# A change to a kernel

A Trainium2 kernel in raw Bass. Each change is traced through the code before it is run; then its result is given, and at the end why.

## The inputs

From the reference program:

~~~python
kernel_name = 'mk_xattn_seq_d4_seqx_r4_14c2b4'
~~~

The reference program's inputs, by name, type and shape:

~~~text
x: float32 [8, 256, 512]
ctx_2048: float32 [8, 256, 512]
mask_BxS2_ik0: int32 [8, 256]
L0_xattn_ln1_w: float32 [512]
L0_xattn_ln1_b: float32 [512]
L0_xattn_ln2_w: float32 [512]
L0_xattn_ln2_b: float32 [512]
L0_xattn_maa_x: float32 [512]
L0_xattn_maa_w1: float32 [512, 160]
L0_xattn_maa_w2: float32 [5, 32, 512]
L0_xattn_maa_stack: float32 [1, 5, 512]
L0_xattn_time_decay: float32 [512]
L0_xattn_td_w1: float32 [512, 64]
L0_xattn_td_w2: float32 [64, 512]
L0_xattn_u: float32 [32, 16, 1]
L0_xattn_Wr: float32 [512, 512]
L0_xattn_Wk: float32 [512, 512]
L0_xattn_Wv: float32 [512, 512]
L0_xattn_Wg: float32 [512, 512]
L0_xattn_Wo: float32 [512, 512]
L0_xattn_gn_w: float32 [512]
L0_xattn_gn_b: float32 [512]
L0_xattn_ffn_maa_k: float32 [512]
L0_xattn_ffn_maa_r: float32 [512]
L0_xattn_Wfk: float32 [512, 512]
L0_xattn_Wfr: float32 [512, 512]
L0_xattn_Wfv: float32 [512, 512]
L1_xattn_q_w: float32 [512, 512]
L1_xattn_q_b: float32 [512]
L1_xattn_kv_w: float32 [512, 1024]
L1_xattn_kv_b: float32 [1024]
L1_xattn_out_w: float32 [512, 512]
L1_xattn_out_b: float32 [512]
L1_xattn_postnorm_w: float32 [512]
L1_xattn_mlp_w1: float32 [512, 2048]
L1_xattn_mlp_b1: float32 [2048]
L1_xattn_mlp_w2: float32 [2048, 512]
L1_xattn_mlp_b2: float32 [512]
L2_xattn_ln1_w: float32 [512]
L2_xattn_ln1_b: float32 [512]
L2_xattn_ln2_w: float32 [512]
L2_xattn_ln2_b: float32 [512]
L2_xattn_maa_x: float32 [512]
L2_xattn_maa_w1: float32 [512, 160]
L2_xattn_maa_w2: float32 [5, 32, 512]
L2_xattn_maa_stack: float32 [5, 512]
L2_xattn_time_decay: float32 [512]
L2_xattn_decay_w1: float32 [512, 64]
L2_xattn_decay_w2: float32 [64, 512]
L2_xattn_faaaa: float32 [32, 16]
L2_xattn_Wr: float32 [512, 512]
L2_xattn_Wk: float32 [512, 512]
L2_xattn_Wv: float32 [512, 512]
L2_xattn_Wg: float32 [512, 512]
L2_xattn_Wo: float32 [512, 512]
L2_xattn_gn_w: float32 [512]
L2_xattn_gn_b: float32 [512]
L2_xattn_ffn_maa_k: float32 [512]
L2_xattn_ffn_maa_r: float32 [512]
L2_xattn_ffn_Wk: float32 [512, 512]
L2_xattn_ffn_Wr: float32 [512, 512]
L2_xattn_ffn_Wv: float32 [512, 512]
L3_xattn_w_q: float32 [512, 512]
L3_xattn_w_k: float32 [512, 512]
L3_xattn_w_v: float32 [512, 512]
L3_xattn_w_o: float32 [512, 512]
L3_xattn_alpha: float32 []
~~~

## The kernel

This version passes the check below. Parts that the changes do not touch are left out, as marked.

~~~python
import numpy as np
from contextlib import ExitStack
import concourse.bass as bass
from concourse import mybir
F32 = mybir.dt.float32
F32R = mybir.dt.float32r
I32 = mybir.dt.int32
ALU = mybir.AluOpType
ACT = mybir.ActivationFunctionType
AX = mybir.AxisListType.X
P = 128
E = 512
NC = E // P
B = 8
T = 256
TT = T // P
S = 16
HT = P // S
DM = 32
# ... lines 20 to 24 left out
NPAR = 16
# ... lines 26 to 30 left out
MIXES = {A_XK: (0, 0, F_XT), A_XW: (1, 1, F_W1), A_XR: (3, 2, A_PK), A_XG: (4, 3, A_PD1), A_XV: (2, 4, A_PR)}
# ... lines 32 to 36 left out
def up_to(n, per, k):
    return n * per + k
def wait(eng, sem, value):
    if not (isinstance(value, int) and value <= 0):
        eng.wait_ge(sem, value)
def wait_apart(eng, s, sem, value):
    eng.wait_ge(sem, value)
    eng.nop().then_inc(s["parted"], 1)
# ... lines 45 to 48 left out
        tt = t if u is None else u * 2 + t
        self.first_t, self.t, self.parity = t, tt, t % 2
        self.wkv, self.behind = 0 <= t < B, in_step(t, C_OT)
        self.ahead, self.first = in_step(t, A_XK), in_step(t, F_XT)
# ... lines 53 to 55 left out
        made = [sum(in_step(i, j) for i in range(-2, t) for j in range(p, NJ, 2)) + B * layer * NJ // 2
                for p in range(2)]
# ... lines 58 to 61 left out
    def fills_before(self, j):
        return self.fills[j % 2] + sum(in_step(self.first_t, i) for i in range(j % 2, j, 2))
# ... lines 64 to 73 left out
def rwkv_layer(nc, layer, k, sems, w, x_src, x_dst):
    ident, stT, s0, selr, red, head8 = k["ident"], k["stT"], k["s0"], k["selr"], k["red"], k["head8"]
    tag = f"r{layer}_"
    with ExitStack() as ctx:
        def sb(name, shape, dt=F32):
            return ctx.enter_context(nc.sbuf_tensor(tag + name, shape, dt))
        wr, wk, wv, wg, wo = (sb(n, [P, NC, E]) for n in ("wr", "wk", "wv", "wg", "wo"))
        wfk, wfr, wfv = (sb(n, [P, NC, E]) for n in ("wfk", "wfr", "wfv"))
        w1 = sb("w1", [P, NC, 5 * DM])
        w2 = sb("w2", [P, E])
# ... lines 84 to 86 left out
        par = sb("par", [P, NPAR, NC])
        decay = [sb(f"decay{i}", [P, NC, T + 1]) for i in range(2)]
        kT = [sb(f"kT{i}", [P, NC, T]) for i in range(2)]
# ... lines 90 to 105 left out
        small = sb("small", [P, 384])
# ... lines 107 to 114 left out
        nhalf = k["nhalf"]
# ... lines 116 to 122 left out
        xs = x_src.rearrange("b (s p) e -> b p s e", p=P)
        xd = x_dst.rearrange("b (s p) e -> b p s e", p=P)
# ... lines 125 to 129 left out
        with nc.Block() as block:
# ... lines 131 to 159 left out
                def free(st, j):
                    wait(pe, s[f"free{j % 2}"], st.fills_before(j))
                    return job_of(st, j)
                def transposes_cm(dst, src):
                    for c in range(NC):
                        for tt in range(TT):
                            m = pe.transpose(dst[:, c, tt * P:(tt + 1) * P], src[:, tt, c * P:(c + 1) * P], ident[:, :])
                    return m
# ... lines 168 to 172 left out
                def product_cm(dst, wt, x):
                    for o in range(NC):
                        for c in range(NC):
                            m = pe.matmul(dst[:, o, :], wt[:, c, o * P:(o + 1) * P], x[:, c, :],
                                          start=(c == 0), stop=(c == NC - 1))
                    return m
                def product_tm(dst, wt, x):
                    for tt in range(TT):
                        for c in range(NC):
                            m = pe.matmul(dst[:, tt, :], x[:, c, tt * P:(tt + 1) * P], wt[:, c, :],
                                          start=(c == 0), stop=(c == NC - 1))
                    return m
# ... lines 185 to 286 left out
            def _(act):
                act.wait_ge(s["weights"], up_to(layer, 16 * 14, 16 * 14))
                act.wait_ge(s["zeros"], up_to(layer, 7, 7))
                def dense(st, j):
                    dt_, dc = job_of(st, j)
                    q = st.parity
                    def made():
                        act.wait_ge(s["dense"], st.job(j))
# ... lines 295 to 305 left out
                    elif j in (C_XT, F_XT):
# ... lines 307 to 311 left out
                        for c in range(NC):
                            m = act.activation(dst[:, c, 1:T + 1], dc[:, c, :], ACT.Identity,
                                               bias=par[:, lb, c:c + 1], scale=par[:, lw, c:c + 1])
# ... lines 315 to 372 left out
                def read_o(st, c):
                    act.wait_ge(s["reduced"], up_to(st.nb, NG, 4 * c + 4))
                    if st.behind and c == 0:
                        act.wait_ge(s["hvar"], up_to(st.nc, 1, 1))
                    act.activation(oP[:, c, :], O[c % 2][:, 0:T], ACT.Copy).then_inc(s["o_read"], 1)
                def body(st):
# ... lines 379 to 396 left out
                pipeline(act, layer, body)
            @block.gpsimd
            def _(pool):
                pool.memset(w2g[:, :], 0.0).then_inc(s["zeros"], 1)
                pool.memset(td2[:, :], 0.0).then_inc(s["zeros"], 1)
                pool.memset(th[:, :, :], 0.0).then_inc(s["zeros"], 1)
                pool.memset(thg[:, :], 0.0).then_inc(s["zeros"], 1)
                pool.memset(td[:, :], 0.0).then_inc(s["zeros"], 1)
                pool.memset(decay[0][:, :, 0:1], 0.0).then_inc(s["zeros"], 1)
                pool.memset(decay[1][:, :, 0:1], 0.0).then_inc(s["zeros"], 1)
# ... lines 407 to 413 stand in the diff
                        _, mv, vare, rstd = norms["2"]
                        wait_apart(pool, s, s["moments2"], up_to(st.nc, 2, 2))
                        inverse_root(s["rstd2"], mv[:, :, 1], vare, rstd, st.nc, 1.0)
                    elif j in MIXES:
                        turn = MIXES[j][1]
                        pool.wait_ge(s["shift_mixed"], up_to(st.na, 20, 4 * turn + 4))
                        m = cm((m0, m1)[turn % 2])
                        pool.tensor_tensor(m, m, ext[:, :, 1:T + 1], ALU.add).then_inc(s["mixed"], 1)
# ... lines 422 to 425 left out
                def scale_heads(st):
                    pool.wait_ge(s["hrs"], up_to(st.nc, ROOT_STEPS, ROOT_STEPS))
                    v = c1[:, :].rearrange("p (h j) -> p h j", j=S)
                    pool.tensor_tensor(v, v, hrs.unsqueeze(2).broadcast_to([P, TT * NC * HT, S]),
                                       ALU.mult).then_inc(s["gn_scaled"], 1)
                def wkv(st, g):
                    if g in ON_POOL:
                        c = g // 4
                        pool.wait_ge(s["scanned"], up_to(st.nb, NG, g + 1))
                        pool.tensor_tensor(state[g % 2][:, :, :], state[g % 2][:, :, :],
                                           rT[st.parity][:, c:c + 1, :].broadcast_to([P, 4, T]),
                                           ALU.mult).then_inc(s["rs_pool"], 1)
                def body(st):
                    for g in range(NG):
                        if st.wkv:
                            wkv(st, g)
                        if st.first and C_FK in SLOTS[g]:
                            _, mv, vare, rstd = norms["1"]
# ... lines 444 to 462 left out
            def _(dve):
                dve.wait_ge(s["weights"], up_to(layer, 16 * 14, 16 * 14))
                def moments(x, n, which):
                    stats, mv, _, rstd = norms[which]
# ... lines 467 to 471 left out
                def normalise(x, out, n, which):
                    stats, mv, _, rstd = norms[which]
# ... lines 474 to 500 left out
                    def made():
                        dve.wait_ge(s["dense"], st.job(j))
# ... lines 503 to 608 left out
                def body(st):
# ... lines 610 to 632 left out
                    if st.ahead:
                        dve.wait_ge(s[f"free{A_VT % 2}"], st.read(A_VT))
# ... lines 635 to 644 left out
    return up_to(st.nb, len(mine), mine.index(g) + 1)
NH = 16
DH = 32
KEYS = 2 * T
KT = KEYS // P
F = 2048
NF = F // P
# ... lines 652 to 659 stand in the diff
        def sb(name, shape, dt=F32):
            return ctx.enter_context(nc.sbuf_tensor("l_" + name, shape, dt))
        wq, wk, wv, wo = (sb(n, [P, NC, E]) for n in ("wq", "wk", "wv", "wo"))
        w1 = sb("w1", [P, NC, F])
        w2 = sb("w2", [P, NF, E])
        par = sb("par", [P, 4 * NC + NF])
        out_b = sb("out_b", [P, E])
        b2 = sb("b2", [P, E])
# ... lines 668 to 734 stand in the diff
                    def done(m):
                        m.then_inc(s["l_dense"], 1)
                    def transposes_cm(dst, src):
                        for c in range(NC):
                            for tt in range(TT):
# ... lines 740 to 786 stand in the diff
                            pe.matmul(V[tt][:, :], qz[:, c, hh, tt * P:(tt + 1) * P], kT[:, c, :],
                                      start=True, stop=True).then_inc(s["l_scores"], 1)
                    def turn(h):
                        pe.wait_ge(s["l_exp"], up_to(n, TT * NH, TT * (h + 1)))
                        _, dc = free(L_P + h)
                        for kt in range(KT):
                            for tt in range(TT):
                                m = pe.transpose(dc[:, kt, tt * P:(tt + 1) * P],
                                                 probs[h % 2][tt][:, kt * P:(kt + 1) * P], ident[:, :])
# ... lines 796 to 803 stand in the diff
                            pe.wait_ge(s["l_o_read"], up_to(n, NC, c - 1))
                        for kt in range(KT):
                            for hh in range(4):
                                h = 4 * c + hh
# ... lines 808 to 880 stand in the diff
                        _, dc = made(L_P + h)
                        if h >= 8:
                            act.wait_ge(s["l_values"], up_to(n, NC, h // 4 - 1))
                        done(act.activation(ring[:, h % 8, :, :], dc, ACT.Copy), L_P + h)
# ... lines 885 to 944 stand in the diff
                        dve.wait_ge(s["l_dense"], made_value(n, j))
# ... lines 946 to 1006 stand in the diff
    scale = float(E) ** -0.5
    with ExitStack() as ctx:
        def sb(name, shape, dt=F32):
            return ctx.enter_context(nc.sbuf_tensor("x_" + name, shape, dt))
        wq, wk, wv, wo = (sb(n, [P, NC, E]) for n in ("wq", "wk", "wv", "wo"))
        wkq = sb("wkq", [P, NC, E])
        wvo = sb("wvo", [P, NC, E])
        alpha = sb("alpha", [P, 1])
        ctok = sb("ctok", [P, TT, E])
        xtok = sb("xtok", [P, TT, E])
        cT = sb("cT", [P, NC, T])
        xT = sb("xT", [P, NC, T])
        kT = sb("kT", [P, NC, T])
        v = sb("v", [P, TT, E])
        probs = sb("probs", [P, TT, T])
        pT = sb("pT", [P, TT, T])
        y = sb("y", [P, TT, E])
        small = sb("small", [P, 32])
        top, neg, total, inv, gain = (small[:, 4 * i:4 * i + TT] for i in range(5))
        D = k["D"]
        dcm = [d[:, :, :].rearrange("p b (c t) -> p (b c) t", t=T) for d in D]
        cs = ctx_dram.rearrange("b (s p) e -> b p s e", p=P)
        xs = x_src.rearrange("b (s p) e -> b p s e", p=P)
        yd = out.rearrange("b (s p) e -> b p s e", p=P)
        def made_value(n, j):
            return up_to(n, 7, j + 1 + 4)
        def fills_before(n, j):
            return up_to(n, 4 - j % 2, j // 2 + 2)
        def batch_end(eng, n):
            eng.nop().then_inc(s["x_batch_done"], 1)
            wait_apart(eng, s, s["x_batch_done"], up_to(n, 4, 4))
        with nc.Block() as block:
# ... lines 1039 to 1051 left out
            def _(pe):
# ... lines 1053 to 1065 left out
                def batch(n):
                    def free(j):
                        pe.wait_ge(s[f"x_free{j % 2}"], fills_before(n, j))
                        return D[j % 2], dcm[j % 2]
                    def evacuated(j):
                        pe.wait_ge(s[f"x_free{j % 2}"], fills_before(n, j) + 1)
                    def done(m):
                        m.then_inc(s["x_dense"], 1)
# ... lines 1074 to 1119 left out
            def _(act):
# ... lines 1121 to 1125 left out
                def batch(n):
                    def made(j):
                        act.wait_ge(s["x_dense"], made_value(n, j))
                        return D[j % 2], dcm[j % 2]
                    def done(m, j):
                        m.then_inc(s[f"x_free{j % 2}"], 1)
# ... lines 1132 to 1139 left out
                    for tt in range(TT):
                        m = act.activation(probs[:, tt, :], dt_[:, tt, 0:T], ACT.Exp, bias=neg[:, tt:tt + 1],
                                           scale=scale, accum_out=total[:, tt:tt + 1])
# ... lines 1143 to 1150 left out
            def _(dve):
                dve.wait_ge(s["x_weights"], 16 * 5)
                def batch(n):
                    def made(j):
                        dve.wait_ge(s["x_dense"], made_value(n, j))
                        return D[j % 2], dcm[j % 2]
# ... lines 1157 to 1159 left out
                    dve.tensor_reduce(top, dt_[:, :, 0:T], AX, ALU.max).then_inc(s["x_top"], 1)
                    dve.wait_ge(s["x_top"], up_to(n, 1, 1))
                    dve.tensor_scalar(neg, top, -scale, None, ALU.mult).then_inc(s["x_neg"], 1)
                    dve.wait_ge(s["x_free0"], fills_before(n, X_S) + 1)
                    dve.reciprocal(inv, total).then_inc(s["x_inv"], 1)
                    dve.wait_ge(s["x_inv"], up_to(n, 1, 1))
                    dve.tensor_scalar(gain, inv, alpha[:, 0:1], None, ALU.mult).then_inc(s["x_gain"], 1)
# ... lines 1167 to 1169 left out
                    for tt in range(TT):
                        m = dve.scalar_tensor_tensor(out=y[:, tt, :], in0=dt_[:, tt, :], scalar=gain[:, tt:tt + 1],
                                                     in1=xtok[:, tt, :], op0=ALU.mult, op1=ALU.add)
                        m.then_inc(s["x_y"], 1)
                    dve.wait_ge(s["x_y"], up_to(n, 2, 2))
                    dve.nop().then_inc(s["x_free0"], 1)
                with dve.Fori(0, B) as n:
                    batch(n)
                    batch_end(dve, n)
RWKV_SEMS = """weights zeros step_done dense free0 free1 spread kv s0_in wrep scanned rs rs_pool reduced o_read
# ... lines 1180 to 1186 stand in the diff
def four_layers(nc, t, out):
    scratch = [nc.dram_tensor(f"x_after_{i}", [B, T, E], F32, kind="Internal").ap() for i in range(3)]
    with ExitStack() as ctx:
        def sb(name, shape, dt=F32):
            return ctx.enter_context(nc.sbuf_tensor(name, shape, dt))
        s = {n: ctx.enter_context(nc.semaphore("s_" + n)) for n in ["constants", "rounded", "parted"] + RWKV_SEMS + LATENT_SEMS + CROSS_SEMS}
# ... lines 1193 to 1199 stand in the diff
        )
        with nc.sbuf_tensor("sel", [P, S, P], F32) as sel, nc.Block() as block:
            @block.sync
            def _(sp):
                for dst, name in ((k["ident"], "c_ident"), (sel, "c_sel"), (k["red"], "c_red"), (k["head8"], "c_head8"),
                                  (k["stT"], "state_rows"), (k["s0"], "state_heads")):
                    sp.dma_start(dst[tuple([slice(None)] * len(dst.shape))], t[name]).then_inc(s["constants"], 16)
                sp.wait_ge(s["constants"], 16 * 6)
            @block.vector
            def _(dve):
                dve.memset(k["nhalf"][:, :], -0.5).then_inc(s["rounded"], 1)
# ... lines 1211 to 1271 left out
~~~

## The check

Each version is built for the chip and then run in the instruction-level simulator with its race detector on. The run must end, and the outputs must be finite and agree with the reference within bounds. A version can fail by a data race, a semaphore race, a deadlock, NaN or inf, wrong values, a read of memory that it has not written, or a refusal by the build. The simulator fills memory that was never written with NaN and refuses most reads of bytes that still belong to an earlier tile.

## Change 1, to the kernel above

~~~diff
--- before.py
+++ after.py
@@ -407,7 +407,7 @@
                 def inverse_root(ssem, var, tmp, out, n, scale):
                     pool.tensor_scalar(tmp, var, scale, EPS, ALU.mult, ALU.add).then_inc(ssem, 1)
                     pool.wait_ge(ssem, up_to(n, 2, 1))
-                    pool.tensor_tensor(out, tmp, nhalf[:, 0:tmp.shape[1]], ALU.pow).then_inc(ssem, 1)
+                    pool.tensor_tensor(out, tmp, nhalf[:, :], ALU.pow).then_inc(ssem, 1)
                 def dense(st, j):
                     q = st.parity
                     if j == C_WO:
@@ -652,8 +652,21 @@
 RMS_EPS = 1e-6
 MASKED = -3e38
 QB, KB, VB, PW, B1 = 0, NC, 2 * NC, 3 * NC, 4 * NC
-L_CT, L_XT, L_Q, L_K, L_V, L_P, L_RT, L_RB, L_OUT, L_NT, L_H, L_M2 = 0, 1, 2, 3, 5, 7, 23, 24, 25, 26, 27, 31
-NJ_L = 32
+L_Q, L_KX, L_VX, L_P = 0, 1, 2, 3
+L_CT, L_RT, L_KC, L_RB, L_KC2, L_OUT, L_VC, L_VC2, L_NT, L_XT = range(L_P + NH, L_P + NH + 10)
+L_H = L_XT + 1
+L_M2 = L_H + 4
+NJ_L = L_M2 + 1
+L_NEXT = (L_CT, L_KC, L_KC2, L_VC, L_VC2, L_XT)
+def in_latent(n, j):
+    if not isinstance(n, int):
+        return True
+    return n + 1 < B if j in L_NEXT else n >= 0
+def latent_jobs(n, j, buffers):
+    before = sum(i % 2 in buffers for i in L_NEXT) if not isinstance(n, int) or n >= 0 else 0
+    per = NJ_L // 2 * len(buffers)
+    own = sum(in_latent(n, i) for i in range(j) if i % 2 in buffers)
+    return (n * per if not isinstance(n, int) or n >= 0 else 0) + (before + own)
 def latent_layer(nc, k, s, w, ctx_dram, mask, x_src, x_dst):
     ident, nhalf = k["ident"], k["nhalf"]
     with ExitStack() as ctx:
@@ -668,67 +681,82 @@
         expand = sb("expand", [NH, E])
         ctok = sb("ctok", [P, TT, E])
         xtok = sb("xtok", [P, TT, E])
-        maski = sb("maski", [P, T], I32)
+        xnew = sb("xnew", [P, TT, E])
         maskb = sb("maskb", [P, KEYS])
+        maski = maskb[:, 0:T].bitcast(I32)
         hT = sb("hT", [P, NC, KEYS])
         qz = sb("qz", [P, NC, 4, T])
         kT = sb("kT", [P, NC, KEYS])
         v = sb("v", [P, KT, E])
         probs = [[sb(f"probs{i}{j}", [P, KEYS]) for j in range(TT)] for i in range(2)]
         ring = sb("ring", [P, 8, KT, T])
-        small = sb("small", [P, 256])
-        top = small[:, 0:TT * NH]
-        neg = small[:, 32:32 + TT * NH]
-        total = small[:, 64:64 + TT * NH]
-        inv = small[:, 96:96 + TT * NH]
-        squares = small[:, 128:130]
-        meane = small[:, 132:134]
-        rstd = small[:, 136:138]
-        invT = sb("invT", [NH, T])
+        small = sb("small", [P, 80])
+        top = small[:, 0:2 * TT]
+        neg = small[:, 4:4 + 2 * TT]
+        squares, meane, rstd = (small[:, o:o + TT] for o in (8, 10, 12))
+        total = small[:, 16:16 + TT * NH]
+        inv = small[:, 48:48 + TT * NH]
+        invT = probs[0][0][0:NH, 0:T]
         D, V, O = k["D"], k["V"], k["O"]
         dcm = [d[:, :, :].rearrange("p b (c t) -> p (b c) t", t=T) for d in D]
         hidden = ring[:, 0:4, :, :].rearrange("p a c t -> p (a c) t")
-        xb = ctok
-        aT = hT[:, :, 0:T]
+        cT, xT = hT[:, :, 0:T], hT[:, :, T:KEYS]
+        aT = xT
         attended = ring[:, 4, :, :].rearrange("p c t -> p (c t)").rearrange("p (s e) -> p s e", s=TT)
-        scratch = ring[:, 5, :, :].rearrange("p c t -> p (c t)").rearrange("p (s e) -> p s e", s=TT)
+        xb = scratch = ring[:, 5, :, :].rearrange("p c t -> p (c t)").rearrange("p (s e) -> p s e", s=TT)
         xn = ring[:, 6, :, :].rearrange("p c t -> p (c t)").rearrange("p (s e) -> p s e", s=TT)
         xnT = ring[:, 7, :, :]
         cs = ctx_dram.rearrange("b (s p) e -> b p s e", p=P)
         xs = x_src.rearrange("b (s p) e -> b p s e", p=P)
         xd = x_dst.rearrange("b (s p) e -> b p s e", p=P)
         def made_value(n, j):
-            return up_to(n, NJ_L, j + 1)
+            return latent_jobs(n, j, (0, 1)) + 1
         def fills_before(n, j):
-            return up_to(n, NJ_L // 2, j // 2)
+            return latent_jobs(n, j, (j % 2,))
+        def batches(eng, body):
+            body(-1)
+            with eng.Fori(0, B - 1) as n:
+                body(n)
+            body(B - 1)
         def batch_end(eng, n):
             eng.nop().then_inc(s["l_batch_done"], 1)
             wait_apart(eng, s, s["l_batch_done"], up_to(n, 5, 5))
         with nc.Block() as block:
             @block.sync
             def _(sp):
-                for dst, name in ((wq, "wq"), (wk, "wk"), (wv, "wv"), (wo, "wo"), (w1, "w1"), (w2, "w2")):
+                for dst, name in ((wk, "wk"), (wv, "wv"), (wq, "wq")):
                     sp.dma_start(dst[:, :, :], w[name].rearrange("(c p) n -> p c n", p=P)).then_inc(s["l_weights"], 16)
                 sp.dma_start(par[:, :], w["par"]).then_inc(s["l_weights"], 16)
-                sp.dma_start(expand[:, :], w["expand"]).then_inc(s["l_weights"], 16)
                 sp.dma_start(out_b[:, :], w["out_b"].partition_broadcast(P)).then_inc(s["l_weights"], 16)
                 sp.dma_start(b2[:, :], w["b2"].partition_broadcast(P)).then_inc(s["l_weights"], 16)
-                with sp.Fori(0, B) as n:
-                    sp.dma_start(ctok[:, :, :], cs[n]).then_inc(s["l_ctx"], 16)
-                    sp.dma_start(xtok[:, :, :], xs[n]).then_inc(s["l_x"], 16)
-                    sp.dma_start(maski[:, :], mask[n].partition_broadcast(P)).then_inc(s["l_mask"], 16)
+                sp.dma_start(ctok[:, :, :], cs[0]).then_inc(s["l_ctx"], 16)
+                sp.dma_start(xtok[:, :, :], xs[0]).then_inc(s["l_x"], 16)
+                sp.dma_start(maski, mask[0].partition_broadcast(P)).then_inc(s["l_mask"], 16)
+                sp.dma_start(wo[:, :, :], w["wo"].rearrange("(c p) n -> p c n", p=P)).then_inc(s["l_late_weights"], 16)
+                sp.dma_start(expand[:, :], w["expand"]).then_inc(s["l_late_weights"], 16)
+                for dst, name in ((w1, "w1"), (w2, "w2")):
+                    sp.dma_start(dst[:, :, :], w[name].rearrange("(c p) n -> p c n", p=P)).then_inc(s["l_late_weights"], 16)
+                def batch(n):
+                    if in_latent(n, L_CT):
+                        sp.dma_start(ctok[:, :, :], cs[n + 1]).then_inc(s["l_ctx"], 16)
+                        wait_apart(sp, s, s["l_masked"], up_to(n, TT * NH, TT * NH))
+                        sp.dma_start(maski, mask[n + 1].partition_broadcast(P)).then_inc(s["l_mask"], 16)
+                        wait_apart(sp, s, s["l_biased"], up_to(n, 1, 1))
+                        sp.dma_start(xtok[:, :, :], xs[n + 1]).then_inc(s["l_x"], 16)
+                    batch_end(sp, n)
                     wait_apart(sp, s, s["l_new"], up_to(n, 1, 1))
-                    sp.dma_start(xd[n], xtok[:, :, :]).then_inc(s["l_stored"], 16)
-                    sp.wait_ge(s["l_stored"], up_to(n, 16, 16))
-                    batch_end(sp, n)
+                    sp.dma_start(xd[n], xnew[:, :, :]).then_inc(s["l_stored"], 16)
+                with sp.Fori(0, B - 1) as n:
+                    batch(n)
+                batch(B - 1)
+                sp.wait_ge(s["l_stored"], up_to(B - 1, 16, 16))
             @block.tensor
             def _(pe):
-                pe.wait_ge(s["l_weights"], 16 * 10)
+                pe.wait_ge(s["l_weights"], 16 * 6)
                 pe.wait_ge(s["l_zeros"], 2)
                 def batch(n):
                     def free(j):
-                        if j >= 2:
-                            pe.wait_ge(s[f"l_free{j % 2}"], fills_before(n, j))
+                        wait(pe, s[f"l_free{j % 2}"], fills_before(n, j))
                         return D[j % 2], dcm[j % 2]
                     def evacuated(j):
                         pe.wait_ge(s[f"l_free{j % 2}"], fills_before(n, j) + 1)
@@ -740,47 +768,23 @@
                                 m = pe.transpose(dst[:, c, tt * P:(tt + 1) * P], src[:, tt, c * P:(c + 1) * P],
                                                  ident[:, :])
                         return m
-                    def product_tm(dst, wt, x, n_in):
-                        for tt in range(TT):
+                    def product_cm(dst, wt, x, tiles):
+                        for i, o in enumerate(tiles):
+                            for c in range(NC):
+                                m = pe.matmul(dst[:, i, :], wt[:, c, o * P:(o + 1) * P], x[:, c, :],
+                                              start=(c == 0), stop=(c == NC - 1))
+                        return m
+                    def product_tm(dst, wt, x, n_in, tiles=range(TT)):
+                        for tt in tiles:
                             for c in range(n_in):
                                 m = pe.matmul(dst[:, tt, :], x[:, c, tt * P:(tt + 1) * P], wt[:, c, :],
                                               start=(c == 0), stop=(c == n_in - 1))
                         return m
-                    pe.wait_ge(s["l_ctx"], up_to(n, 16, 16))
-                    _, dc = free(L_CT)
-                    done(transposes_cm(dc, ctok))
-                    pe.wait_ge(s["l_x"], up_to(n, 16, 16))
-                    _, dc = free(L_XT)
-                    done(transposes_cm(dc, xtok))
-                    evacuated(L_XT)
-                    _, dc = free(L_Q)
-                    for o in range(NC):
-                        for c in range(NC):
-                            m = pe.matmul(dc[:, o, :], wq[:, c, o * P:(o + 1) * P], hT[:, c, T:KEYS],
-                                          start=(c == 0), stop=(c == NC - 1))
-                    done(m)
-                    for half in range(2):
-                        dt_, _ = free(L_K + half)
-                        for i in range(2):
-                            o = 2 * half + i
-                            for c in range(NC):
-                                m = pe.matmul(dt_[:, i, :], wk[:, c, o * P:(o + 1) * P], hT[:, c, :],
-                                              start=(c == 0), stop=(c == NC - 1))
-                        done(m)
-                    for half in range(2):
-                        dt_, _ = free(L_V + half)
-                        for i in range(2):
-                            kt = 2 * half + i
-                            for c in range(NC):
-                                m = pe.matmul(dt_[:, i, :], hT[:, c, kt * P:(kt + 1) * P], wv[:, c, :],
-                                              start=(c == 0), stop=(c == NC - 1))
-                        done(m)
                     def scores(h):
                         c, hh = h // 4, h % 4
                         if h == 0:
                             evacuated(L_Q)
-                            evacuated(L_K)
-                            evacuated(L_K + 1)
+                            evacuated(L_KX)
                         for tt in range(TT):
                             if h >= 1:
                                 pe.wait_ge(s["l_masked"], up_to(n, TT * NH, TT * (h - 1) + tt + 1))
@@ -796,8 +800,7 @@
                         done(m)
                     def values(c):
                         if c == 0:
-                            evacuated(L_V)
-                            evacuated(L_V + 1)
+                            evacuated(L_VX)
                         evacuated(L_P + 4 * c + 2)
                         evacuated(L_P + 4 * c + 3)
                         if c >= 2:
@@ -808,73 +811,93 @@
                                 m = pe.matmul(O[c % 2][DH * hh:DH * hh + DH, 0:T], v[:, kt, h * DH:(h + 1) * DH],
                                               ring[:, h % 8, kt, :], start=(kt == 0), stop=(kt == KT - 1))
                         m.then_inc(s["l_values"], 1)
-                    for h in range(NH + 2):
-                        if h < NH:
-                            scores(h)
-                        if 1 <= h <= NH:
-                            turn(h - 1)
-                        if h >= 5 and (h - 5) % 4 == 0:
-                            values((h - 5) // 4)
-                    dt_, _ = free(L_RT)
-                    pe.wait_ge(s["l_inv"], up_to(n, 1, 1))
-                    for tt in range(TT):
-                        m = pe.transpose(dt_[0:NH, 0, tt * P:(tt + 1) * P], inv[:, tt * NH:(tt + 1) * NH], ident[:, :])
-                    done(m)
-                    evacuated(L_RT)
-                    _, dc = free(L_RB)
-                    for c in range(NC):
-                        m = pe.matmul(dc[:, c, :], expand[:, c * P:(c + 1) * P], invT[:, :], start=True, stop=True)
-                    done(m)
-                    dt_, _ = free(L_OUT)
-                    pe.wait_ge(s["l_attended"], up_to(n, NC, NC))
-                    done(product_tm(dt_, wo, aT, NC))
-                    _, dc = free(L_NT)
-                    pe.wait_ge(s["l_normed"], up_to(n, 2, 2))
-                    done(transposes_cm(dc, xn))
-                    evacuated(L_NT)
-                    for part in range(4):
-                        _, dc = free(L_H + part)
-                        for i in range(4):
-                            o = 4 * part + i
-                            for c in range(NC):
-                                m = pe.matmul(dc[:, i, :], w1[:, c, o * P:(o + 1) * P], xnT[:, c, :],
-                                              start=(c == 0), stop=(c == NC - 1))
+                    this, more = in_latent(n, L_Q), in_latent(n, L_CT)
+                    if this:
+                        _, dc = free(L_Q)
+                        done(product_cm(dc, wq, xT, range(NC)))
+                        _, dc = free(L_KX)
+                        done(product_cm(dc, wk, xT, range(NC)))
+                        dt_, _ = free(L_VX)
+                        done(product_tm(dt_, wv, xT, NC))
+                        for h in range(NH + 2):
+                            if h < NH:
+                                scores(h)
+                            if 1 <= h <= NH:
+                                turn(h - 1)
+                            if h >= 5 and (h - 5) % 4 == 0:
+                                values((h - 5) // 4)
+                    if more:
+                        pe.wait_ge(s["l_ctx"], up_to(n + 1, 16, 16))
+                        _, dc = free(L_CT)
+                        done(transposes_cm(dc, ctok))
+                    if this:
+                        dt_, _ = free(L_RT)
+                        pe.wait_ge(s["l_inv"], up_to(n, 1, 1))
+                        for tt in range(TT):
+                            m = pe.transpose(dt_[0:NH, 0, tt * P:(tt + 1) * P], inv[:, tt * NH:(tt + 1) * NH], ident[:, :])
                         done(m)
-                    dt_, _ = free(L_M2)
-                    evacuated(L_H + 2)
-                    evacuated(L_H + 3)
-                    done(product_tm(dt_, w2, hidden, NF))
-                with pe.Fori(0, B) as n:
-                    batch(n)
-                    pe.wait_ge(s["l_dense"], made_value(n, L_M2))
-                    batch_end(pe, n)
+                    if more:
+                        evacuated(L_CT)
+                        _, dc = free(L_KC)
+                        done(product_cm(dc, wk, cT, (0, 1)))
+                    if this:
+                        pe.wait_ge(s["l_late_weights"], 16 * 4)
+                        evacuated(L_RT)
+                        _, dc = free(L_RB)
+                        for c in range(NC):
+                            m = pe.matmul(dc[:, c, :], expand[:, c * P:(c + 1) * P], invT, start=True, stop=True)
+                        done(m)
+                    if more:
+                        _, dc = free(L_KC2)
+                        done(product_cm(dc, wk, cT, (2, 3)))
+                    if this:
+                        dt_, _ = free(L_OUT)
+                        pe.wait_ge(s["l_attended"], up_to(n, NC, NC))
+                        done(product_tm(dt_, wo, aT, NC))
+                    if more:
+                        for tt, j in enumerate((L_VC, L_VC2)):
+                            dt_, _ = free(j)
+                            done(product_tm(dt_, wv, cT, NC, (tt,)))
+                    if this:
+                        _, dc = free(L_NT)
+                        pe.wait_ge(s["l_normed"], up_to(n, 2, 2))
+                        done(transposes_cm(dc, xn))
+                    if more:
+                        pe.wait_ge(s["l_x"], up_to(n + 1, 16, 16))
+                        _, dc = free(L_XT)
+                        done(transposes_cm(dc, xtok))
+                    if this:
+                        evacuated(L_NT)
+                        for part in range(4):
+                            _, dc = free(L_H + part)
+                            done(product_cm(dc, w1, xnT, range(4 * part, 4 * part + 4)))
+                        dt_, _ = free(L_M2)
+                        evacuated(L_H + 2)
+                        evacuated(L_H + 3)
+                        done(product_tm(dt_, w2, hidden, NF))
+                        pe.wait_ge(s["l_dense"], made_value(n, L_M2))
+                        batch_end(pe, n)
+                    else:
+                        evacuated(L_XT)
+                batches(pe, batch)
             @block.scalar
             def _(act):
-                act.wait_ge(s["l_weights"], 16 * 10)
+                act.wait_ge(s["l_weights"], 16 * 6)
                 def batch(n):
                     def made(j):
                         act.wait_ge(s["l_dense"], made_value(n, j))
                         return D[j % 2], dcm[j % 2]
                     def done(m, j):
                         m.then_inc(s[f"l_free{j % 2}"], 1)
-                    _, dc = made(L_CT)
-                    done(act.activation(hT[:, :, 0:T], dc, ACT.Copy), L_CT)
-                    _, dc = made(L_XT)
-                    done(act.activation(hT[:, :, T:KEYS], dc, ACT.Copy), L_XT)
-                    for half in range(2):
-                        dt_, _ = made(L_K + half)
-                        for i in range(2):
-                            o = 2 * half + i
-                            m = act.activation(kT[:, o, :], dt_[:, i, :], ACT.Identity, bias=par[:, KB + o:KB + o + 1])
-                        done(m, L_K + half)
-                    for half in range(2):
-                        dt_, _ = made(L_V + half)
-                        done(act.activation(v[:, 2 * half:2 * half + 2, :], dt_[:, :, :], ACT.Copy), L_V + half)
+                    def keys(j, src, dst, tiles):
+                        for i, o in enumerate(tiles):
+                            m = act.activation(dst[:, o, :], src[:, i, :], ACT.Identity, bias=par[:, KB + o:KB + o + 1])
+                        done(m, j)
                     def exps(h):
                         act.wait_ge(s["l_neg"], up_to(n, NH, h + 1))
                         for tt in range(TT):
                             p_ = probs[h % 2][tt]
-                            act.activation(p_[:, :], p_[:, :], ACT.Exp, bias=neg[:, TT * h + tt:TT * h + tt + 1],
+                            act.activation(p_[:, :], p_[:, :], ACT.Exp, bias=neg[:, TT * (h % 2) + tt:TT * (h % 2) + tt + 1],
                                            scale=1.0 / DH, accum_out=total[:, tt * NH + h:tt * NH + h + 1])\
                                .then_inc(s["l_exp"], 1)
                     def evacuate(h):
@@ -885,60 +908,90 @@
                     def read_o(c):
                         act.wait_ge(s["l_values"], up_to(n, NC, c + 1))
                         act.activation(aT[:, c, :], O[c % 2][:, 0:T], ACT.Copy).then_inc(s["l_o_read"], 1)
-                    for h in range(NH + 2):
-                        if h < NH:
-                            exps(h)
-                        if 1 <= h <= NH and (h - 1) % 2 == 0:
-                            evacuate(h - 1)
-                        if h >= 6 and (h - 6) % 4 == 0:
-                            read_o((h - 6) // 4)
-                    read_o(NC - 1)
-                    dt_, _ = made(L_RT)
-                    done(act.activation(invT[:, :], dt_[0:NH, 0, 0:T], ACT.Copy), L_RT)
-                    act.wait_ge(s["l_scaled"], up_to(n, 1, 1))
-                    for c in range(NC):
-                        act.activation(aT[:, c, :], aT[:, c, :], ACT.Identity, bias=par[:, VB + c:VB + c + 1])\
-                           .then_inc(s["l_attended"], 1)
-                    act.wait_ge(s["l_residual"], up_to(n, 1, 1))
-                    for tt in range(TT):
-                        act.activation(scratch[:, tt, :], attended[:, tt, :], ACT.Square,
-                                       accum_out=squares[:, tt:tt + 1]).then_inc(s["l_squares"], 1)
-                    _, dc = made(L_NT)
-                    for c in range(NC):
-                        m = act.activation(xnT[:, c, :], dc[:, c, :], ACT.Copy, scale=par[:, PW + c:PW + c + 1])
-                    done(m, L_NT)
-                    for part in range(4):
-                        _, dc = made(L_H + part)
-                        for i in range(4):
-                            o = 4 * part + i
-                            m = act.activation(hidden[:, o, :], dc[:, i, :], ACT.Gelu_apprx_tanh,
-                                               bias=par[:, B1 + o:B1 + o + 1])
-                        done(m, L_H + part)
-                with act.Fori(0, B) as n:
-                    batch(n)
-                    act.wait_ge(s[f"l_free{(L_H + 3) % 2}"], fills_before(n, L_H + 3) + 1)
-                    batch_end(act, n)
+                    this, more = in_latent(n, L_Q), in_latent(n, L_CT)
+                    if this:
+                        _, dc = made(L_KX)
+                        keys(L_KX, dc, kT[:, :, T:KEYS], range(NC))
+                        dt_, _ = made(L_VX)
+                        done(act.activation(v[:, TT:KT, :], dt_[:, :, :], ACT.Copy), L_VX)
+                        for h in range(NH + 2):
+                            if h < NH:
+                                exps(h)
+                            if 1 <= h <= NH and (h - 1) % 2 == 0:
+                                evacuate(h - 1)
+                            if h >= 6 and (h - 6) % 4 == 0:
+                                read_o((h - 6) // 4)
+                        read_o(NC - 1)
+                    if more:
+                        _, dc = made(L_CT)
+                        done(act.activation(cT, dc, ACT.Copy), L_CT)
+                    if this:
+                        dt_, _ = made(L_RT)
+                        done(act.activation(invT, dt_[0:NH, 0, 0:T], ACT.Copy), L_RT)
+                    if more:
+                        _, dc = made(L_KC)
+                        keys(L_KC, dc, kT[:, :, 0:T], (0, 1))
+                    if this:
+                        act.wait_ge(s["l_scaled"], up_to(n, 1, 1))
+                        for c in range(NC):
+                            act.activation(aT[:, c, :], aT[:, c, :], ACT.Identity, bias=par[:, VB + c:VB + c + 1])\
+                               .then_inc(s["l_attended"], 1)
+                    if more:
+                        _, dc = made(L_KC2)
+                        keys(L_KC2, dc, kT[:, :, 0:T], (2, 3))
+                    if this:
+                        act.wait_ge(s["l_residual"], up_to(n, 1, 1))
+                        for tt in range(TT):
+                            act.activation(scratch[:, tt, :], attended[:, tt, :], ACT.Square,
+                                           accum_out=squares[:, tt:tt + 1]).then_inc(s["l_squares"], 1)
+                    if more:
+                        for tt, j in enumerate((L_VC, L_VC2)):
+                            dt_, _ = made(j)
+                            done(act.activation(v[:, tt, :], dt_[:, tt, :], ACT.Copy), j)
+                    if this:
+                        _, dc = made(L_NT)
+                        for c in range(NC):
+                            m = act.activation(xnT[:, c, :], dc[:, c, :], ACT.Copy, scale=par[:, PW + c:PW + c + 1])
+                        done(m, L_NT)
+                        for part in range(4):
+                            _, dc = made(L_H + part)
+                            for i in range(4):
+                                o = 4 * part + i
+                                m = act.activation(hidden[:, o, :], dc[:, i, :], ACT.Gelu_apprx_tanh,
+                                                   bias=par[:, B1 + o:B1 + o + 1])
+                            done(m, L_H + part)
+                        act.wait_ge(s[f"l_free{(L_H + 3) % 2}"], fills_before(n, L_H + 3) + 1)
+                        batch_end(act, n)
+                batches(act, batch)
             @block.gpsimd
             def _(pool):
                 pool.memset(qz[:, :, :, :], 0.0).then_inc(s["l_zeros"], 1)
                 pool.memset(maskb[:, T:KEYS], 0.0).then_inc(s["l_zeros"], 1)
-                pool.wait_ge(s["l_weights"], 16 * 10)
-                with pool.Fori(0, B) as n:
+                pool.wait_ge(s["l_weights"], 16 * 6)
+                def batch(n, first):
+                    if not first:
+                        wait_apart(pool, s, s["l_stored"], up_to(n - 1, 16, 16))
                     pool.wait_ge(s["l_x"], up_to(n, 16, 16))
-                    pool.wait_ge(s["l_dense"], made_value(n, L_XT))
                     for tt in range(TT):
-                        pool.tensor_tensor(xb[:, tt, :], xtok[:, tt, :], out_b[:, :], ALU.add)
-                        m = pool.tensor_tensor(xtok[:, tt, :], xtok[:, tt, :], b2[:, :], ALU.add)
-                    m.then_inc(s["l_biased"], 1)
+                        pool.tensor_tensor(xnew[:, tt, :], xtok[:, tt, :], b2[:, :], ALU.add).then_inc(s["l_xnew"], 1)
+                    pool.wait_ge(s["l_values"], up_to(n, NC, NC))
+                    for tt in range(TT):
+                        pool.tensor_tensor(xb[:, tt, :], xtok[:, tt, :], out_b[:, :], ALU.add).then_inc(s["l_xb"], 1)
+                    pool.wait_ge(s["l_xnew"], up_to(n, TT, TT))
+                    pool.wait_ge(s["l_xb"], up_to(n, TT, TT))
+                    pool.nop().then_inc(s["l_biased"], 1)
                     wait_apart(pool, s, s["l_squares"], up_to(n, 2, 2))
                     pool.tensor_scalar(meane, squares, 1.0 / E, RMS_EPS, ALU.mult, ALU.add).then_inc(s["l_rstd"], 1)
                     pool.wait_ge(s["l_rstd"], up_to(n, 2, 1))
-                    pool.tensor_tensor(rstd, meane, nhalf[:, 0:2], ALU.pow).then_inc(s["l_rstd"], 1)
+                    pool.tensor_tensor(rstd, meane, nhalf[:, :], ALU.pow).then_inc(s["l_rstd"], 1)
                     pool.wait_ge(s["l_rstd"], up_to(n, 2, 2))
                     batch_end(pool, n)
+                batch(0, True)
+                with pool.Fori(1, B) as n:
+                    batch(n, False)
             @block.vector
             def _(dve):
-                dve.wait_ge(s["l_weights"], 16 * 10)
+                dve.wait_ge(s["l_weights"], 16 * 6)
                 dve.wait_ge(s["l_zeros"], 2)
                 def batch(n):
                     def made(j):
@@ -946,61 +999,66 @@
                         return D[j % 2], dcm[j % 2]
                     def done(m, j):
                         m.then_inc(s[f"l_free{j % 2}"], 1)
-                    dve.wait_ge(s["l_mask"], up_to(n, 16, 16))
-                    dve.tensor_scalar(maskb[:, 0:T], maski[:, :], 0.0, MASKED, ALU.is_equal, ALU.mult)\
-                       .then_inc(s["l_bias"], 1)
-                    _, dc = made(L_Q)
-                    for hh in range(4):
-                        r = slice(DH * hh, DH * hh + DH)
-                        m = dve.tensor_tensor(qz[r, :, hh, :], dc[r, :, :],
-                                              par[r, QB:QB + NC].unsqueeze(2).broadcast_to([DH, NC, T]), ALU.add)
-                    done(m, L_Q)
-                    dve.wait_ge(s["l_bias"], up_to(n, 1, 1))
                     def mask_and_max(h):
                         if h >= 2:
                             dve.wait_ge(s["l_dense"], made_value(n, L_P + h - 2))
                         for tt in range(TT):
                             wait_apart(dve, s, s["l_scores"], up_to(n, TT * NH, TT * h + tt + 1))
                             dve.tensor_tensor_reduce(probs[h % 2][tt][:, :], V[tt][:, :], maskb[:, :], 1.0, MASKED,
-                                                     ALU.add, ALU.max, top[:, TT * h + tt:TT * h + tt + 1])\
+                                                     ALU.add, ALU.max, top[:, TT * (h % 2) + tt:TT * (h % 2) + tt + 1])\
                                .then_inc(s["l_masked"], 1)
                         dve.wait_ge(s["l_masked"], up_to(n, TT * NH, TT * h + TT))
-                        dve.tensor_scalar(neg[:, TT * h:TT * h + TT], top[:, TT * h:TT * h + TT], -1.0 / DH, None,
-                                          ALU.mult).then_inc(s["l_neg"], 1)
+                        at = slice(TT * (h % 2), TT * (h % 2) + TT)
+                        dve.tensor_scalar(neg[:, at], top[:, at], -1.0 / DH, None, ALU.mult).then_inc(s["l_neg"], 1)
                     def evacuate(h):
                         _, dc = made(L_P + h)
                         if h >= 8:
                             dve.wait_ge(s["l_values"], up_to(n, NC, h // 4 - 1))
                         done(dve.tensor_copy(ring[:, h % 8, :, :], dc), L_P + h)
-                    for h in range(NH + 2):
-                        if h < NH:
-                            mask_and_max(h)
-                        if 1 <= h <= NH and (h - 1) % 2 == 1:
-                            evacuate(h - 1)
-                    dve.wait_ge(s["l_exp"], up_to(n, TT * NH, TT * NH))
-                    dve.reciprocal(inv, total).then_inc(s["l_inv"], 1)
-                    _, dc = made(L_RB)
-                    dve.wait_ge(s["l_o_read"], up_to(n, NC, NC))
-                    m = dve.tensor_tensor(aT[:, :, :], aT[:, :, :], dc, ALU.mult)
-                    done(m, L_RB)
-                    dve.wait_ge(s[f"l_free{L_RB % 2}"], fills_before(n, L_RB) + 1)
-                    dve.nop().then_inc(s["l_scaled"], 1)
-                    dt_, _ = made(L_OUT)
-                    dve.wait_ge(s["l_biased"], up_to(n, 1, 1))
-                    done(dve.tensor_tensor(attended, xb[:, :, :], dt_[:, :, :], ALU.add), L_OUT)
-                    dve.wait_ge(s[f"l_free{L_OUT % 2}"], fills_before(n, L_OUT) + 1)
-                    dve.nop().then_inc(s["l_residual"], 1)
-                    dve.wait_ge(s["l_rstd"], up_to(n, 2, 2))
-                    for tt in range(TT):
-                        dve.tensor_scalar(xn[:, tt, :], attended[:, tt, :], rstd[:, tt:tt + 1], None, ALU.mult)\
-                           .then_inc(s["l_normed"], 1)
-                    dt_, _ = made(L_M2)
-                    done(dve.tensor_tensor(xtok[:, :, :], xtok[:, :, :], dt_[:, :, :], ALU.add), L_M2)
-                    dve.wait_ge(s[f"l_free{L_M2 % 2}"], fills_before(n, L_M2) + 1)
-                    dve.nop().then_inc(s["l_new"], 1)
-                with dve.Fori(0, B) as n:
-                    batch(n)
-                    batch_end(dve, n)
+                    this, more = in_latent(n, L_Q), in_latent(n, L_CT)
+                    if this:
+                        dve.wait_ge(s["l_mask"], up_to(n, 16, 16))
+                        dve.tensor_scalar(maskb[:, 0:T], maski, 0.0, MASKED, ALU.is_equal, ALU.mult)\
+                           .then_inc(s["l_bias"], 1)
+                        _, dc = made(L_Q)
+                        for hh in range(4):
+                            r = slice(DH * hh, DH * hh + DH)
+                            m = dve.tensor_tensor(qz[r, :, hh, :], dc[r, :, :],
+                                                  par[r, QB:QB + NC].unsqueeze(2).broadcast_to([DH, NC, T]), ALU.add)
+                        done(m, L_Q)
+                        dve.wait_ge(s["l_bias"], up_to(n, 1, 1))
+                        for h in range(NH + 2):
+                            if h < NH:
+                                mask_and_max(h)
+                            if 1 <= h <= NH and (h - 1) % 2 == 1:
+                                evacuate(h - 1)
+                        dve.wait_ge(s["l_exp"], up_to(n, TT * NH, TT * NH))
+                        dve.reciprocal(inv, total).then_inc(s["l_inv"], 1)
+                        _, dc = made(L_RB)
+                        dve.wait_ge(s["l_o_read"], up_to(n, NC, NC))
+                        m = dve.tensor_tensor(aT[:, :, :], aT[:, :, :], dc, ALU.mult)
+                        done(m, L_RB)
+                        dve.wait_ge(s[f"l_free{L_RB % 2}"], fills_before(n, L_RB) + 1)
+                        dve.nop().then_inc(s["l_scaled"], 1)
+                        dt_, _ = made(L_OUT)
+                        dve.wait_ge(s["l_biased"], up_to(n, 1, 1))
+                        done(dve.tensor_tensor(attended, xb[:, :, :], dt_[:, :, :], ALU.add), L_OUT)
+                        dve.wait_ge(s[f"l_free{L_OUT % 2}"], fills_before(n, L_OUT) + 1)
+                        dve.nop().then_inc(s["l_residual"], 1)
+                        dve.wait_ge(s["l_rstd"], up_to(n, 2, 2))
+                        for tt in range(TT):
+                            dve.tensor_scalar(xn[:, tt, :], attended[:, tt, :], rstd[:, tt:tt + 1], None, ALU.mult)\
+                               .then_inc(s["l_normed"], 1)
+                    if more:
+                        _, dc = made(L_XT)
+                        done(dve.tensor_copy(xT, dc), L_XT)
+                    if this:
+                        dt_, _ = made(L_M2)
+                        done(dve.tensor_tensor(xnew[:, :, :], xnew[:, :, :], dt_[:, :, :], ALU.add), L_M2)
+                        dve.wait_ge(s[f"l_free{L_M2 % 2}"], fills_before(n, L_M2) + 1)
+                        dve.nop().then_inc(s["l_new"], 1)
+                        batch_end(dve, n)
+                batches(dve, batch)
 X_CT, X_XT, X_K, X_V, X_S, X_PT, X_O = range(7)
 def cross_layer(nc, k, s, w, ctx_dram, x_src, out):
     ident = k["ident"]
@@ -1180,7 +1238,7 @@
 x_residual x_new x_stored x_loaded centred squared hsum hvar hve hrs gn_scaled gated stats1 moments1 rstd1 normed1
 stats2 moments2 rstd2 normed2 shifted1 shifted2 mix0 mix2 kk tanh1 shift_mixed mixed tanh_d decay v v_high
 v_low g_tanh ruk""".split()
-LATENT_SEMS = """l_batch_done l_weights l_zeros l_ctx l_x l_mask l_bias l_dense l_free0 l_free1 l_scores l_masked
+LATENT_SEMS = """l_batch_done l_weights l_late_weights l_xb l_xnew l_zeros l_ctx l_x l_mask l_bias l_dense l_free0 l_free1 l_scores l_masked
 l_neg l_exp l_values l_o_read l_inv l_scaled l_attended l_residual l_squares l_biased l_rstd l_normed l_new
 l_stored""".split()
 CROSS_SEMS = """x_batch_done x_weights x_ctx x_x x_dense x_free0 x_free1 x_top x_neg x_inv x_gain x_y x_out""".split()
@@ -1193,7 +1251,7 @@
         k = dict(
             ident=sb("ident", [P, P]), stT=sb("stT", [P, B, 2, NC]), s0=sb("s0", [P, B, NC, S]),
             selr=sb("selr", [P, S, P], F32R), red=sb("red", [P, 4, 32]), head8=sb("head8", [P, HT]),
-            nhalf=sb("nhalf", [P, 64]),
+            nhalf=sb("nhalf", [P, TT]),
             D=[ctx.enter_context(nc.psum_tensor(f"D{i}", [P, 2, 512], F32)) for i in range(2)],
             V=[ctx.enter_context(nc.psum_tensor(f"V{i}", [P, 512], F32)) for i in range(2)],
             O=[ctx.enter_context(nc.psum_tensor(f"O{i}", [P, 512], F32)) for i in range(2)],
~~~

### Trace

1. The diff in order.
   - `inverse_root` reads `nhalf[:, :]`, and `nhalf` shrinks from 64 columns to TT = 2.
   - The latent job numbers become Q 0, KX 1, VX 2, P 3..18, CT 19, RT 20, KC 21, RB 22, KC2 23, OUT 24, VC 25, VC2 26, NT 27, XT 28, H 29..32, M2 33, with NJ_L = 34.
   - `in_latent`, `latent_jobs` and a prologue batch n = -1 are new.
   - New or shared buffers: `xnew`; `maski` on `maskb`; `invT` on `probs[0][0]`; `aT` on `xT`; `xb` and `scratch` on ring slot 5; a smaller `small`.
   - Sync loads weights in two groups and prefetches ctok, mask and xtok for batch n+1. It stores from `xnew`.
   - PE, ACT and DVE are reordered around `this` and `more`. Three semaphores are added: `l_late_weights`, `l_xb` and `l_xnew`.

2. `nhalf`: the visible callers pass `mv[:, :, 1]`, and the latent call passes `meane` = small[:, 10:12]; both are two wide. `dve.memset(k["nhalf"][:, :], -0.5)` fills both columns. Other readers of `nhalf` would be in left-out lines. The printed operand shapes agree.

3. Do the job counts agree with the increments? L_NEXT = 19, 21, 23, 25, 26, 28, so four are odd and two even. The prologue issues CT, KC, KC2, VC, VC2, XT in numeric order, for 6 `l_dense` increments, 4 `l_free1` and 2 `l_free0`.
   - Batch 0: `made_value(0, L_Q)` = 0 + 6 + 0 + 1 = 7, the seventh job. `fills_before(0, L_KX)` = 4 and `fills_before(0, L_Q)` = 2.
   - Middle batch 3: Q has 3*34 + 6 + 1 = 109, and each parity adds 3*17.
   - Batch 7: 7*34 + 6 jobs precede it, and `own` skips L_NEXT, as the PE code does.
   The formulas and the issue order match throughout.

4. Does every job have one evacuation? ACT takes KX, VX, P for even h, CT, RT, KC, KC2, VC, VC2, NT and H. DVE takes Q, P for odd h, RB, OUT, XT and M2. That covers 34. Could the interleaving deadlock? ACT copies CT, RT and KC before it waits `l_scaled`; PE has issued RB by then, needing only RT evacuated. KC2 is issued before OUT, which waits `l_attended`. ACT squares wait for OUT, and VC waits only for KC2 to be freed. VC2 waits for OUT freed by DVE; NT waits for `l_normed`. DVE reaches XT after that, and XT needs VC2 freed by ACT. No cycle appears.

5. Aliases. `aT` over `xT`: `read_o(0)` waits `l_values`, which PE raises after Q, KX and VX. DVE's `tensor_copy(xT, dc)` waits for XT, which PE issues after OUT has read `aT`. Next batch's Q waits for all even frees, XT's among them; at n = 0 that is 2. `cT` is rewritten only after the next CT, behind VC2 on PE, where matmuls complete in order. `kT` and `v` context halves are written after PE's scores and values, and their frees come before KX and VX start. These uses are ordered.

6. `invT` on partitions 0..15 of `probs[0][0]`: h = 14's transposes precede CT and RT on PE, so ACT's write is later. `xb` in ring slot 5: Pool waits for `l_values` = 4(n+1), when no matmul reads the ring. ACT overwrites the slot as `scratch` only after `l_residual`, raised once DVE's reading add has freed OUT. `top` and `neg` have two halves, and from h = 2 DVE waits for `l_dense` of `L_P + h - 2`, which follows `l_exp`. Closed.

7. Weights: before the common wait Sync issues wk, wv, wq, par, out_b and b2, six DMAs, and the engines wait 96. The late group is wo, expand, w1 and w2, four, and PE waits 64 before RB. `batch_done` gets five increments, from Sync, PE, ACT, DVE and Pool. `xnew`: Pool waits `l_stored` for n-1 before rewriting it. The store waits for `l_new`. These totals are right.

8. Sync prefetch, mask and xtok. At n = 0 the mask DMA waits `l_masked` ≥ 32, after the last `maskb` read. The xtok DMA waits `l_biased` ≥ 1; Pool raises that after `l_values`, hence after PE's prologue XT transposes and after its own reads. Both writes have a wait for their readers.

9. Sync prefetch, ctok. Who holds back `sp.dma_start(ctok[:, :, :], cs[n + 1])`? It is the first instruction of `batch(n)`.
   - n = 3: Sync has passed `batch_end(sp, 2)`, which needs PE's increment for batch 2, after PE's CT transposes of cs[3]. Ordered.
   - n = 0: no batch end comes earlier. Sync issues `ctok <- cs[0]`, then xtok, mask and the four late weight loads, with no `wait_ge` anywhere, enters `sp.Fori(0, B - 1)`, and issues `ctok <- cs[1]`.
   The reader of cs[0] is PE's prologue: `pe.wait_ge(s["l_ctx"], 16)`, then `transposes_cm(dc, ctok)`. Nothing from PE reaches Sync before the second DMA. The next Sync wait, on `l_masked`, is behind the DMA.

10. Can queue position close it? The late loads stand between the two ctok DMAs, but the Trainium skill's DMA page says two DMAs on one engine or queue are not ordered, and that the available ordering is the completion semaphore. Sync waits for neither `l_ctx` nor any PE job here. So the second write of `ctok` is unordered with the first write and with PE's reads. A large weight transfer makes the bad overlap unlikely in time but supplies no order. The removed old code ended each batch with `batch_end` before reloading ctok; the prologue has no such point for Sync.

11. A second effect is on `l_ctx`: both DMAs add 16, and PE's wait for 16 may be outstanding when the second is issued. The same DMA page warns that two in-flight DMAs sharing a semaphore can jointly meet a threshold. That is a semaphore race from the same missing edge. The overwritten bytes are touched before that DMA's completion increment, so the memory conflict is met earlier.

12. Weighing: counts, aliases and evacuation order hold. The one fault is the unguarded `ctok <- cs[1]` at n = 0, present on every schedule as a missing order. Data values might survive, since the reload is late. The forecast is a data race on `ctok` between this DMA and the prologue's transposes (or the first load), with the `l_ctx` semaphore race as the nearest alternative.

Verdict before the run: it fails with a data race (chance of passing: 12 in 100).

### Result

The version failed with a data race.

~~~text
RaceCondition: Single-core race (core 0)
WRITE(l_ctok) without proper synchronization with prior op WRITE(l_ctok) that updates s_l_ctx to 16, but this WRITE only waited on s_l_ctx >= 0. Both are SDMA packets (numbered per (queue, engine) ring, over the whole run, in the order their producers registered them): prior is packets on HWDGE queue of SP (qSPDynamicHW) engines 0,1,2,3,4,5,6,7,8,9,10,11,12,13,14,15 (#50 on engine 0); current is packets on HWDGE queue of SP (qSPDynamicHW) engines 0,1,2,3,4,5,6,7,8,9,10,11,12,13,14,15 (#57 on engine 0): same ring (engine 0), but no packet from #50 up to (not including) #57 carries DMB or WB, an [cut]
Prior Instruction I-7429 :  SP DMACopy out=[dt.float32@l_ctok_set:[[1024, 128], [512, 2], [1, 512]]] in=[dt.float32@in_ctx_set:[[512, 128], [65536, 2], [1, 512]]] queue=qSPDynamicHW mode=Copy oob_is_err=True cce_op=AluOpType.bypass single_packet=False ant_dge_precooked=True  update:S[s_l_ctx]+=16
Current Instruction I-7447 :  SP DMACopy out=[dt.float32@l_ctok_set:[[1024, 128], [512, 2], [1, 512]], R64[SP_bcreg0_lo:SP_bcreg0_hi]] in=[dt.float32@in_ctx_set:R[SP_tmp_7445][[512, 128], [65536, 2], [1, 512]], R64[SP_bcreg0_lo:SP_bcreg0_hi]] queue=qSPDynamicHW mode=Copy oob_is_err=True cce_op=AluOpType.bypass single_packet=False ant_dge_precooked=True  update:S[s_l_ctx]+=16
~~~

## Trying a fix

Step 9 found it: I-7429 is `ctok <- cs[0]`, raising `l_ctx` to 16; I-7447 is the loop's `ctok <- cs[n + 1]`, waiting only for 0. Sync needs PE's completed transposes first; `latent_jobs(n, 0, (0, 1))` gives 6 at n = 0. The message is cut after the ring test.

~~~diff
--- before.py
+++ after.py
@@ -739,4 +739,5 @@
                 def batch(n):
                     if in_latent(n, L_CT):
+                        wait_apart(sp, s, s["l_dense"], latent_jobs(n, 0, (0, 1)))
                         sp.dma_start(ctok[:, :, :], cs[n + 1]).then_inc(s["l_ctx"], 16)
                         wait_apart(sp, s, s["l_masked"], up_to(n, TT * NH, TT * NH))
~~~

Six `l_dense` increments put PE's wait on `l_ctx` and its reads of `cs[0]` before the reload, closing both the data conflict and the `l_ctx` race. For later n, 34n + 6 is already reached by the batch end. Sync has issued every load the prologue needs, so no cycle appears; a later fault that the first race hid is the main risk. Chance of passing: 83 in 100.

The patched version passed the check.

The run confirms that the wait on `l_dense` closes the race on `ctok`, and no second fault showed; the patched version was not run on a chip. It cures the fault with more order than needed: at n = 0 the reload waits for six jobs, although CT, the first, is the reader of `ctok`. That gives up the reload's overlap with the five later prologue jobs. The rest of the change is kept.

## Why change 1 failed

The deciding rule is the one that the Trainium skill's DMA page gives: two DMAs on one queue are not ordered, and only the full completion semaphore says that the first has landed. Sync need not take that wait itself. PE waits for `l_ctx` before CT, so a Sync wait that counts CT orders both the first write and its reads.

A chip is exposed too: cs[1] may land before cs[0] has finished or before the transposes read it, giving wrong values on an unlucky timing. The old kernel was protected by `batch_end(sp, n)` before each reload.

The trace in hindsight. The forecast was right, by the right cause: step 9 found the unguarded reload, and step 10 correctly refused queue order. Step 4 is false where it says RB was issued "needing only RT evacuated": PE also waits `l_late_weights` for 64 before it, and `evacuated(L_CT)` before KC, which precedes RB. Its no-cycle conclusion still stands, since Sync issues those loads without waiting.

The result settles the pair left open in step 12: first load against second load. Step 11's `l_ctx` semaphore race was not reported. Step 2 left readers of `nhalf` in unprinted lines open; the later pass shows no fault there in the simulator.

To carry over. When a loop's prefetch is paired with a first load hoisted before the loop, check trip 0 separately: the end-of-batch handshake that protects later reloads has not yet happened, and a shared DMA queue does not order the second write after the first.
